# First version of a hand-synchronised DLRM tower: one-hot table lookups, row gathers, pairwise interactions and a three-layer MLP

A Trainium2 kernel in raw Bass, reviewed for correctness before it was run.

## The reference

~~~python
import numpy as np
import jax
import jax.numpy as jnp
def _softmax(x, axis=-1):
    return jax.nn.softmax(x, axis=axis)
def _gelu(x):
    return jax.nn.gelu(x, approximate=True)
def _silu(x):
    return jax.nn.silu(x)
def _sigmoid(x):
    return jax.nn.sigmoid(x)
def _layernorm(x, axis=-1, eps=1e-05):
    m = jnp.mean(x, axis=axis, keepdims=True)
    v = jnp.var(x, axis=axis, keepdims=True)
    return (x - m) / jnp.sqrt(v + eps)
def _scatter_add(tgt, idx, src, axis=0):
    return tgt.at[idx].add(src)
def _segment_sum(src, seg, n):
    return jax.ops.segment_sum(src, seg, n)
kernel_name = 'mk_dlrm_tower_d1_rec_r8_8aba16'
def setup_inputs(seed: int=0):
    np.random.seed(seed)
    _w = jnp.asarray
    def _rec_inputs():
        import jax
        import jax.numpy as jnp
        _tk = jax.random.key(seed)
        ids = jnp.stack([jax.random.randint(jax.random.fold_in(_tk, 200 + f), (512,), 0, v, jnp.int32) for f, v in enumerate([125000, 12500, 1250, 1000, 1000, 12500, 1250, 12500, 1250, 12500, 1250, 1000, 1000, 12500, 1250, 12500, 1000, 1000, 1250, 1000, 1000, 1250, 12500, 1000, 12500, 1000])], axis=1)
        tbl_0 = 0.05 * jax.random.normal(jax.random.fold_in(_tk, 500 + 0), (125000, 128), jnp.float32)
        tbl_1 = 0.05 * jax.random.normal(jax.random.fold_in(_tk, 500 + 1), (12500, 128), jnp.float32)
        tbl_2 = 0.05 * jax.random.normal(jax.random.fold_in(_tk, 500 + 2), (1250, 128), jnp.float32)
        tbl_3 = 0.05 * jax.random.normal(jax.random.fold_in(_tk, 500 + 3), (1000, 128), jnp.float32)
        tbl_4 = 0.05 * jax.random.normal(jax.random.fold_in(_tk, 500 + 4), (1000, 128), jnp.float32)
        tbl_5 = 0.05 * jax.random.normal(jax.random.fold_in(_tk, 500 + 5), (12500, 128), jnp.float32)
        tbl_6 = 0.05 * jax.random.normal(jax.random.fold_in(_tk, 500 + 6), (1250, 128), jnp.float32)
        tbl_7 = 0.05 * jax.random.normal(jax.random.fold_in(_tk, 500 + 7), (12500, 128), jnp.float32)
        tbl_8 = 0.05 * jax.random.normal(jax.random.fold_in(_tk, 500 + 8), (1250, 128), jnp.float32)
        tbl_9 = 0.05 * jax.random.normal(jax.random.fold_in(_tk, 500 + 9), (12500, 128), jnp.float32)
        tbl_10 = 0.05 * jax.random.normal(jax.random.fold_in(_tk, 500 + 10), (1250, 128), jnp.float32)
        tbl_11 = 0.05 * jax.random.normal(jax.random.fold_in(_tk, 500 + 11), (1000, 128), jnp.float32)
        tbl_12 = 0.05 * jax.random.normal(jax.random.fold_in(_tk, 500 + 12), (1000, 128), jnp.float32)
        tbl_13 = 0.05 * jax.random.normal(jax.random.fold_in(_tk, 500 + 13), (12500, 128), jnp.float32)
        tbl_14 = 0.05 * jax.random.normal(jax.random.fold_in(_tk, 500 + 14), (1250, 128), jnp.float32)
        tbl_15 = 0.05 * jax.random.normal(jax.random.fold_in(_tk, 500 + 15), (12500, 128), jnp.float32)
        tbl_16 = 0.05 * jax.random.normal(jax.random.fold_in(_tk, 500 + 16), (1000, 128), jnp.float32)
        tbl_17 = 0.05 * jax.random.normal(jax.random.fold_in(_tk, 500 + 17), (1000, 128), jnp.float32)
        tbl_18 = 0.05 * jax.random.normal(jax.random.fold_in(_tk, 500 + 18), (1250, 128), jnp.float32)
        tbl_19 = 0.05 * jax.random.normal(jax.random.fold_in(_tk, 500 + 19), (1000, 128), jnp.float32)
        tbl_20 = 0.05 * jax.random.normal(jax.random.fold_in(_tk, 500 + 20), (1000, 128), jnp.float32)
        tbl_21 = 0.05 * jax.random.normal(jax.random.fold_in(_tk, 500 + 21), (1250, 128), jnp.float32)
        tbl_22 = 0.05 * jax.random.normal(jax.random.fold_in(_tk, 500 + 22), (12500, 128), jnp.float32)
        tbl_23 = 0.05 * jax.random.normal(jax.random.fold_in(_tk, 500 + 23), (1000, 128), jnp.float32)
        tbl_24 = 0.05 * jax.random.normal(jax.random.fold_in(_tk, 500 + 24), (12500, 128), jnp.float32)
        tbl_25 = 0.05 * jax.random.normal(jax.random.fold_in(_tk, 500 + 25), (1000, 128), jnp.float32)
        _rk = jax.random.fold_in(_tk, 7)
        r_dense_features = -0.000520686 + 1.00062 * jax.random.normal(jax.random.fold_in(_rk, 101), (512, 128), jnp.float32)
        W_top1 = 0.0405887 * jax.random.normal(jax.random.fold_in(_tk, 801), (607, 512), jnp.float32)
        W_top2 = 0.0441942 * jax.random.normal(jax.random.fold_in(_tk, 802), (512, 256), jnp.float32)
        W_top3 = 0.0625 * jax.random.normal(jax.random.fold_in(_tk, 803), (256, 1), jnp.float32)
        b_top1 = jnp.zeros((512,), jnp.float32)
        b_top2 = jnp.zeros((256,), jnp.float32)
        return (r_dense_features, ids, tbl_0, tbl_1, tbl_2, tbl_3, tbl_4, tbl_5, tbl_6, tbl_7, tbl_8, tbl_9, tbl_10, tbl_11, tbl_12, tbl_13, tbl_14, tbl_15, tbl_16, tbl_17, tbl_18, tbl_19, tbl_20, tbl_21, tbl_22, tbl_23, tbl_24, tbl_25, W_top1, b_top1, W_top2, b_top2, W_top3)
    r_dense_features, ids, tbl_0, tbl_1, tbl_2, tbl_3, tbl_4, tbl_5, tbl_6, tbl_7, tbl_8, tbl_9, tbl_10, tbl_11, tbl_12, tbl_13, tbl_14, tbl_15, tbl_16, tbl_17, tbl_18, tbl_19, tbl_20, tbl_21, tbl_22, tbl_23, tbl_24, tbl_25, W_top1, b_top1, W_top2, b_top2, W_top3 = _rec_inputs()
    def _L0_rec_setup():
        import jax, jax.numpy as jnp
        import numpy as np
        F = 26
        B, D = (2048, 128)
        _IU0, _IU1 = np.triu_indices(F + 1, k=1)
        _IU0 = jnp.asarray(_IU0)
        _IU1 = jnp.asarray(_IU1)
        key = jax.random.key(seed)
        k1, k2 = jax.random.split(key)
        dense_features = jax.random.normal(k1, (B, D), dtype=jnp.float32)
        sparse_features = jax.random.normal(k2, (B, F, D), dtype=jnp.float32)
        return {'dense_features': dense_features, 'sparse_features': sparse_features}
    _L0_rec_all = _L0_rec_setup()
    _L0_rec_in = {k: v for k, v in _L0_rec_all.items() if k in ()}
    del _L0_rec_all
    return {'r_dense_features': r_dense_features, 'ids': ids, 'tbl_0': tbl_0, 'tbl_1': tbl_1, 'tbl_2': tbl_2, 'tbl_3': tbl_3, 'tbl_4': tbl_4, 'tbl_5': tbl_5, 'tbl_6': tbl_6, 'tbl_7': tbl_7, 'tbl_8': tbl_8, 'tbl_9': tbl_9, 'tbl_10': tbl_10, 'tbl_11': tbl_11, 'tbl_12': tbl_12, 'tbl_13': tbl_13, 'tbl_14': tbl_14, 'tbl_15': tbl_15, 'tbl_16': tbl_16, 'tbl_17': tbl_17, 'tbl_18': tbl_18, 'tbl_19': tbl_19, 'tbl_20': tbl_20, 'tbl_21': tbl_21, 'tbl_22': tbl_22, 'tbl_23': tbl_23, 'tbl_24': tbl_24, 'tbl_25': tbl_25, 'W_top1': W_top1, 'b_top1': b_top1, 'W_top2': W_top2, 'b_top2': b_top2, 'W_top3': W_top3}
def reference(r_dense_features, ids, tbl_0, tbl_1, tbl_2, tbl_3, tbl_4, tbl_5, tbl_6, tbl_7, tbl_8, tbl_9, tbl_10, tbl_11, tbl_12, tbl_13, tbl_14, tbl_15, tbl_16, tbl_17, tbl_18, tbl_19, tbl_20, tbl_21, tbl_22, tbl_23, tbl_24, tbl_25, W_top1, b_top1, W_top2, b_top2, W_top3):
    import jax
    import jax.numpy as jnp
    def _L0_rec_ref(dense_features, sparse_features):
        import jax, jax.numpy as jnp
        import numpy as np
        F = 26
        B, D = (2048, 128)
        _IU0, _IU1 = np.triu_indices(F + 1, k=1)
        _IU0 = jnp.asarray(_IU0)
        _IU1 = jnp.asarray(_IU1)
        combined = jnp.concatenate([dense_features[:, None, :], sparse_features], axis=1)
        interactions = jnp.einsum('bfd,bgd->bfg', combined, combined)
        interactions_flat = interactions[:, _IU0, _IU1]
        return jnp.concatenate([dense_features, interactions_flat], axis=1)
    e = jnp.stack([tbl_0[ids[:, 0]], tbl_1[ids[:, 1]], tbl_2[ids[:, 2]], tbl_3[ids[:, 3]], tbl_4[ids[:, 4]], tbl_5[ids[:, 5]], tbl_6[ids[:, 6]], tbl_7[ids[:, 7]], tbl_8[ids[:, 8]], tbl_9[ids[:, 9]], tbl_10[ids[:, 10]], tbl_11[ids[:, 11]], tbl_12[ids[:, 12]], tbl_13[ids[:, 13]], tbl_14[ids[:, 14]], tbl_15[ids[:, 15]], tbl_16[ids[:, 16]], tbl_17[ids[:, 17]], tbl_18[ids[:, 18]], tbl_19[ids[:, 19]], tbl_20[ids[:, 20]], tbl_21[ids[:, 21]], tbl_22[ids[:, 22]], tbl_23[ids[:, 23]], tbl_24[ids[:, 24]], tbl_25[ids[:, 25]]], axis=1)
    z = _L0_rec_ref(r_dense_features, e)
    z = z.reshape(z.shape[0], -1)
    h = jnp.concatenate([z, r_dense_features], axis=1)
    h = jnp.maximum(h @ W_top1 + b_top1, 0.0)
    h = jnp.maximum(h @ W_top2 + b_top2, 0.0)
    y = h @ W_top3
    return y
_drawn_inputs = setup_inputs
def setup_inputs(seed=0):
    import zlib
    import numpy as np
    out = dict(_drawn_inputs(seed))
    spreads = {'b_top1': (0.0, 0.1), 'b_top2': (0.0, 0.1)}
    factors = {}
    for name, (base, spread) in spreads.items():
        noise = np.random.default_rng([zlib.crc32(name.encode()), seed]).standard_normal(out[name].shape)
        drawn = base * np.exp(spread * noise) if base else spread * noise
        out[name] = jnp.asarray(drawn.astype(out[name].dtype))
    for name, factor in factors.items():
        out[name] = (out[name] * factor).astype(out[name].dtype)
    return out
~~~

## The kernel

A first version; none has passed the check yet.

The kernel computes the whole tower for 512 samples on one core. Eight 1000-row tables are looked up on the tensor engine as one-hot products in float32r, with each table split into a high and a low part. The other eighteen tables are gathered by indirect DMA and transposed. Each sample's 27 vectors are multiplied into a Gram block, four samples at a time in four column tiles, and the blocks are spread into `pairs` so that the first layer can contract them against a rearranged `W_top1`. The work runs over four tiles of 128 samples, with double-buffered PSUM and explicit semaphores between five engines.

~~~python
from contextlib import ExitStack
import concourse.bass as bass
from concourse import mybir
from concourse.alu_op_type import AluOpType as ALU
F32 = mybir.dt.float32
F32R = mybir.dt.float32r
I32 = mybir.dt.int32
ACT = mybir.ActivationFunctionType
P = 128
QUAD = 32
RING = 4
class Plan:
    LOOKED_UP = 8
    ROWS = 1000
    def __init__(self, table_rows):
        small = [f for f, rows in enumerate(table_rows) if rows == self.ROWS]
        self.by_product = small[:self.LOOKED_UP]
        self.gathered = [f for f in range(len(table_rows)) if f not in self.by_product]
        self.slots = [0] + [1 + f for f in self.gathered + self.by_product]
        self.n = len(self.slots)
        self.per_quad = -(-(self.n - 1) // 4)
    def pair_row(self, f, g):
        a, b = sorted((self.slots[f], self.slots[g]))
        return P + a * self.n - a * (a + 1) // 2 + (b - a - 1)
def build_tower(nc, plan, dense_t, gather_ids, product_ids, tables, w_pairs, W_top1, W_top2,
                b1_cols, b2_cols, w3_cols, out):
    D, B = dense_t.shape
    N1, N2 = W_top2.shape
    NT = B // P
    NG, NP = len(plan.gathered), len(plan.by_product)
    NV = plan.n
    J = plan.per_quad
    KR = next(k for k in range(P, 0, -1) if plan.ROWS % k == 0)
    KT = plan.ROWS // KR
    PER_BANK = 512 // P
    NB = -(-NG // PER_BANK)
    C1, C2 = N1 // P, N2 // P
    HALF = QUAD // 2
    assert D == P and NV <= QUAD and KT * KR == plan.ROWS and HALF * (NV - 1) <= 512 and C1 == 4
    turns = [[("turn", t, k) for k in range(NB)] for t in range(NT)]
    early = []
    waiting = list(turns[0])
    for n in range(NP):
        early.append(("lookup", n))
        if n >= 1 and waiting:
            early.append(waiting.pop(0))
    early += waiting
    def looked_up(n):
        return early.index(("lookup", n)) + 1
    with ExitStack() as ctx:
        def sb(name, shape, dt=F32):
            return ctx.enter_context(nc.sbuf_tensor(name, shape, dt))
        def ps(name, shape):
            return ctx.enter_context(nc.psum_tensor(name, shape, F32))
        def sem(name):
            return ctx.enter_context(nc.semaphore(name))
        ids_g = sb("ids_g", [P, NT * NG], I32)
        ids_p = sb("ids_p", [KR, RING, B], I32)
        raw = sb("raw", [KR, RING, KT * D])
        high = sb("high", [KR, 2, KT * D], F32R)
        low = sb("low", [KR, 2, KT * D], F32R)
        onehot = sb("onehot", [KR, 2 * KT, B], F32R)
        row_int = sb("row_int", [P, KT], I32)
        row_no = sb("row_no", [P, KT])
        ident = sb("ident", [P, P])
        rows = sb("rows", [P, NT, NG, D])
        dense = sb("dense", [D, B])
        vecs = sb("vecs", [D, B, NV])
        pairs = sb("pairs", [P, 2, J, P])
        wp = sb("wp", [P, J, N1])
        wd_ab = sb("wd_ab", [D, 2, N1])
        wd = sb("wd", [D, N1])
        w2 = sb("w2", [P, C1, N2])
        w3 = sb("w3", [P, C2])
        b1 = sb("b1", [P, C1])
        b2 = sb("b2", [P, C2])
        h1 = sb("h1", [P, 2, C1, P])
        h2 = sb("h2", [P, 2, C2, P])
        y = sb("y", [1, B])
        bank = [ps(f"bank{k}", [P, 512]) for k in range(2)]
        gram = [ps(f"gram{k}", [P, 2, 512]) for k in range(2)]
        topA = ps("topA", [P, 512])
        topB = ps("topB", [P, 512])
        ids_g_in = sem("ids_g_in")
        table_in = [sem(f"table_in{n}") for n in range(NP)]
        dense_in = sem("dense_in")
        wp_in = sem("wp_in")
        wd_in = sem("wd_in")
        small_in = sem("small_in")
        rows_in = [[sem(f"rows_in{t}_{k}") for k in range(NB)] for t in range(NT)]
        out_done = sem("out_done")
        ident_zeroed = sem("ident_zeroed")
        pairs_zeroed = sem("pairs_zeroed")
        ident_ready = sem("ident_ready")
        iota_done = sem("iota_done")
        row_no_ready = sem("row_no_ready")
        high_ready = sem("high_ready")
        low_ready = sem("low_ready")
        onehot_ready = sem("onehot_ready")
        bank_full = sem("bank_full")
        bank_copied = sem("bank_copied")
        dense_ready = sem("dense_ready")
        gram_ready = sem("gram_ready")
        pairs_act = sem("pairs_act")
        pairs_dve = sem("pairs_dve")
        l1a = sem("l1a")
        l1b = sem("l1b")
        h1a_ready = sem("h1a_ready")
        h1b_ready = sem("h1b_ready")
        l2_done = sem("l2_done")
        h2_ready = sem("h2_ready")
        l3_done = sem("l3_done")
        y_ready = sem("y_ready")
        block = ctx.enter_context(nc.Block())
        def spread(copy, t, i):
            for q in range(4):
                n = min(J, NV - 1 - J * q)
                src = gram[t % 2][QUAD * i:QUAD * i + NV, :, 0:HALF * (NV - 1)].rearrange(
                    "f k (c g) -> f k c g", g=NV - 1)[:, :, :, J * q:J * q + n]
                dst = pairs[QUAD * q:QUAD * q + NV, t % 2, 0:n, QUAD * i:QUAD * (i + 1)].rearrange(
                    "f j (k c) -> f k c j", k=2)
                last = copy(dst, src)
            return last
        @block.sync
        def _(sp):
            sp.dma_start(ids_g[:, :], gather_ids).then_inc(ids_g_in, 16)
            def table(n):
                if n >= RING:
                    sp.wait_ge(low_ready, n - RING + 1)
                    sp.wait_ge(onehot_ready, (n - RING + 1) * KT)
                sp.dma_start(raw[:, n % RING, :], tables[plan.by_product[n]].rearrange(
                    "(p k) d -> p (k d)", k=KT)).then_inc(table_in[n], 16)
                sp.dma_start(ids_p[:, n % RING, :], product_ids[n:n + 1, :].to_broadcast([KR, B])).then_inc(table_in[n], 16)
            def load_weights():
                sp.dma_start(wp[:, :, :], w_pairs).then_inc(wp_in, 16)
                sp.dma_start(w2[:, :, :], W_top2.rearrange("(c p) n -> p c n", p=P)).then_inc(small_in, 16)
                sp.dma_start(w3[:, :], w3_cols).then_inc(small_in, 16)
                sp.dma_start(b1[:, :], b1_cols).then_inc(small_in, 16)
                sp.dma_start(b2[:, :], b2_cols).then_inc(small_in, 16)
            table(0)
            table(1)
            sp.dma_start(dense[:, :], dense_t).then_inc(dense_in, 16)
            sp.dma_start(wd_ab[:, 0, :], W_top1[0:D, :]).then_inc(wd_in, 16)
            sp.dma_start(wd_ab[:, 1, :], W_top1[W_top1.shape[0] - D:, :]).then_inc(wd_in, 16)
            for n in range(2, NP):
                table(n)
                if n == RING - 1:
                    load_weights()
            sp.wait_ge(y_ready, NT)
            sp.dma_start(out, y[:, :]).then_inc(out_done, 16)
            sp.wait_ge(out_done, 16)
        @block.gpsimd
        def _(pool):
            pool.iota(row_int[:, :], pattern=[[1, KT]], base=0, channel_multiplier=KT).then_inc(iota_done, 1)
            pool.memset(ident[:, :], 0.0).then_inc(ident_zeroed, 1)
            pool.wait_ge(ident_zeroed, 1)
            pool.affine_select(out=ident[:, :], in_=ident[:, :], compare_op=ALU.not_equal, fill=1.0, base=0,
                               pattern=[[-1, P]], channel_multiplier=1).then_inc(ident_ready, 1)
            pool.wait_ge(ids_g_in, 16)
            for t in range(NT):
                for s, f in enumerate(plan.gathered):
                    pool.indirect_dma_start(
                        rows[:, t, s, :], None, tables[f],
                        bass.IndirectOffsetOnAxis(ap=ids_g[:, t * NG + s:t * NG + s + 1], axis=0),
                    ).then_inc(rows_in[t][s // PER_BANK], 16)
        @block.scalar
        def _(act):
            def split_high(n):
                act.wait_ge(table_in[n], 32)
                if n >= 2:
                    act.wait_ge(bank_full, looked_up(n - 2))
                act.activation(high[:, n % 2, :], raw[:, n % RING, :], ACT.Copy).then_inc(high_ready, 1)
            copied = [0]
            def copy_bank(item):
                m = copied[0]
                copied[0] += 1
                act.wait_ge(bank_full, m + 1)
                if item[0] == "lookup":
                    dst, src = vecs[:, :, 1 + NG + item[1]], bank[m % 2][:, :]
                else:
                    _, t, k = item
                    s = PER_BANK * k
                    n = min(PER_BANK, NG - s)
                    dst = vecs[:, t * P:(t + 1) * P, 1 + s:1 + s + n].rearrange("d b s -> d s b")
                    src = bank[m % 2][:, 0:n * P].rearrange("d (s b) -> d s b", s=n)
                act.activation(dst, src, ACT.Copy).then_inc(bank_copied, 1)
            def spread_act(t):
                act.wait_ge(gram_ready, t + 1)
                if t == 0:
                    act.wait_ge(pairs_zeroed, 1)
                if t >= 2:
                    act.wait_ge(l1b, t - 1)
                for i in (0, 1):
                    spread(lambda o, x: act.activation(o, x, ACT.Copy), t, i).then_inc(pairs_act, 1)
            def relu1(t):
                if t == 0:
                    act.wait_ge(small_in, 64)
                act.wait_ge(l1a, t + 1)
                if t >= 2:
                    act.wait_ge(l2_done, t - 1)
                for c in (0, 1):
                    act.activation(h1[:, t % 2, c, :], topA[:, c * P:(c + 1) * P], ACT.Relu,
                                   bias=b1[:, c:c + 1]).then_inc(h1a_ready, 1)
            def relu2(t):
                act.wait_ge(l2_done, t + 1)
                if t >= 2:
                    act.wait_ge(l3_done, t - 1)
                for c in range(C2):
                    act.activation(h2[:, t % 2, c, :], topA[:, 256 + c * P:256 + (c + 1) * P], ACT.Relu,
                                   bias=b2[:, c:c + 1]).then_inc(h2_ready, 1)
            split_high(0)
            split_high(1)
            for item in early:
                copy_bank(item)
                if item[0] == "lookup" and item[1] + 2 < NP:
                    split_high(item[1] + 2)
            for t in range(NT):
                spread_act(t)
                if t >= 1:
                    relu2(t - 1)
                if t + 1 < NT:
                    for item in turns[t + 1][:2]:
                        copy_bank(item)
                relu1(t)
                if t + 1 < NT:
                    for item in turns[t + 1][2:]:
                        copy_bank(item)
            relu2(NT - 1)
        @block.vector
        def _(dve):
            dve.memset(pairs[:, :, :, :], 0.0).then_inc(pairs_zeroed, 1)
            dve.wait_ge(iota_done, 1)
            dve.tensor_copy(row_no[:, :], row_int[:, :]).then_inc(row_no_ready, 1)
            dve.wait_ge(row_no_ready, 1)
            def compare(n, k):
                dve.tensor_scalar(onehot[:, (n % 2) * KT + k, :], ids_p[:, n % RING, :], row_no[0:KR, k:k + 1], None,
                                  ALU.is_equal).then_inc(onehot_ready, 1)
            for n in range(NP):
                dve.wait_ge(table_in[n], 32)
                if n >= 2:
                    dve.wait_ge(bank_full, looked_up(n - 2))
                compare(n, 0)
                dve.wait_ge(high_ready, n + 1)
                dve.tensor_tensor(low[:, n % 2, :], raw[:, n % RING, :], high[:, n % 2, :].bitcast(F32),
                                  ALU.subtract).then_inc(low_ready, 1)
                for k in range(1, KT):
                    compare(n, k)
                if n == 1:
                    dve.wait_ge(dense_in, 16)
                    dve.tensor_copy(vecs[:, :, 0], dense[:, :]).then_inc(dense_ready, 1)
                    dve.wait_ge(wd_in, 32)
                    dve.tensor_tensor(wd[:, :], wd_ab[:, 0, :], wd_ab[:, 1, :], ALU.add).then_inc(dense_ready, 1)
            def spread_dve(t):
                dve.wait_ge(gram_ready, t + 1)
                if t == 0:
                    dve.wait_ge(pairs_zeroed, 1)
                if t >= 2:
                    dve.wait_ge(l1b, t - 1)
                for i in (2, 3):
                    spread(lambda o, x: dve.tensor_copy(o, x), t, i).then_inc(pairs_dve, 1)
            def relu1(t):
                if t == 0:
                    dve.wait_ge(small_in, 64)
                dve.wait_ge(l1b, t + 1)
                if t >= 2:
                    dve.wait_ge(l2_done, t - 1)
                for c in (2, 3):
                    dve.tensor_scalar(h1[:, t % 2, c, :], topB[:, (c - 2) * P:(c - 1) * P], b1[:, c:c + 1], 0.0,
                                      ALU.add, ALU.max).then_inc(h1b_ready, 1)
            def copy_y(t):
                dve.wait_ge(l3_done, t + 1)
                dve.tensor_copy(y[0:1, t * P:(t + 1) * P], topB[0:1, 256:256 + P]).then_inc(y_ready, 1)
            for t in range(NT):
                spread_dve(t)
                if t >= 1:
                    copy_y(t - 1)
                relu1(t)
            copy_y(NT - 1)
        @block.tensor
        def _(pe):
            filled = [0]
            def fill_bank(item):
                m = filled[0]
                filled[0] += 1
                if m >= 2:
                    pe.wait_ge(bank_copied, m - 1)
                dst = bank[m % 2]
                if item[0] == "lookup":
                    n = item[1]
                    for k in range(KT):
                        pe.wait_ge(onehot_ready, n * KT + k + 1)
                        if k == 0:
                            pe.wait_ge(high_ready, n + 1)
                        hot = onehot[:, (n % 2) * KT + k, :]
                        pe.matmul(dst[:, :], high[:, n % 2, k * D:(k + 1) * D], hot, start=(k == 0), stop=False)
                        if k == 0:
                            pe.wait_ge(low_ready, n + 1)
                        last = pe.matmul(dst[:, :], low[:, n % 2, k * D:(k + 1) * D], hot, start=False,
                                         stop=(k == KT - 1))
                    last.then_inc(bank_full, 1)
                else:
                    _, t, k = item
                    s, n = PER_BANK * k, min(PER_BANK, NG - PER_BANK * k)
                    pe.wait_ge(rows_in[t][k], 16 * n)
                    for x in range(n):
                        last = pe.transpose(dst[:, x * P:(x + 1) * P], rows[:, t, s + x, :], ident[:, :])
                    last.then_inc(bank_full, 1)
            def make_gram(t, copied):
                pe.wait_ge(bank_copied, copied)
                if t == 0:
                    pe.wait_ge(dense_ready, 2)
                if t >= 2:
                    pe.wait_ge(pairs_act, 2 * (t - 1))
                    pe.wait_ge(pairs_dve, 2 * (t - 1))
                for c in range(QUAD):
                    for i in range(4):
                        b = t * P + QUAD * i + c
                        col = (c % HALF) * (NV - 1)
                        last = pe.matmul(gram[t % 2][QUAD * i:QUAD * i + NV, c // HALF, col:col + NV - 1],
                                         vecs[:, b, 0:NV], vecs[:, b, 1:NV], start=True, stop=True)
                last.then_inc(gram_ready, 1)
            def layer1(t):
                if t == 0:
                    pe.wait_ge(wp_in, 16)
                pe.wait_ge(pairs_act, 2 * (t + 1))
                pe.wait_ge(pairs_dve, 2 * (t + 1))
                if t >= 1:
                    pe.wait_ge(h2_ready, C2 * t)
                for c in range(C1):
                    if t >= 1 and c == 2:
                        pe.wait_ge(y_ready, t)
                    dst = (topA, topB)[c // 2][:, (c % 2) * P:(c % 2 + 1) * P]
                    n = slice(c * P, (c + 1) * P)
                    pe.matmul(dst, wd[:, n], dense[:, t * P:(t + 1) * P], start=True, stop=False)
                    for j in range(J):
                        last = pe.matmul(dst, wp[:, j, n], pairs[:, t % 2, j, :], start=False, stop=(j == J - 1))
                    if c == 1:
                        last.then_inc(l1a, 1)
                last.then_inc(l1b, 1)
            def layer2(t):
                pe.wait_ge(h1a_ready, 2 * (t + 1))
                pe.wait_ge(h1b_ready, 2 * (t + 1))
                for c2 in range(C2):
                    dst = topA[:, 256 + c2 * P:256 + (c2 + 1) * P]
                    for c in range(C1):
                        last = pe.matmul(dst, w2[:, c, c2 * P:(c2 + 1) * P], h1[:, t % 2, c, :], start=(c == 0),
                                         stop=(c == C1 - 1))
                last.then_inc(l2_done, 1)
            def layer3(t):
                pe.wait_ge(h2_ready, C2 * (t + 1))
                for c in range(C2):
                    last = pe.matmul(topB[0:1, 256:256 + P], w3[:, c:c + 1], h2[:, t % 2, c, :], start=(c == 0),
                                     stop=(c == C2 - 1))
                last.then_inc(l3_done, 1)
            pe.wait_ge(ident_ready, 1)
            for item in early:
                fill_bank(item)
            done = len(early)
            for t in range(NT):
                make_gram(t, done)
                if t == 0:
                    pe.wait_ge(small_in, 64)
                if t >= 1:
                    layer2(t - 1)
                if t + 1 < NT:
                    for item in turns[t + 1][:2]:
                        fill_bank(item)
                if t >= 1:
                    layer3(t - 1)
                layer1(t)
                if t + 1 < NT:
                    for item in turns[t + 1][2:]:
                        fill_bank(item)
                    done += NB
            layer2(NT - 1)
            layer3(NT - 1)
def kernel(**inputs):
    import numpy as np
    import concourse.bacc as bacc
    from concourse.bass_utils import run_bass_kernel_spmd
    dense = np.asarray(inputs["r_dense_features"])
    ids = np.asarray(inputs["ids"])
    B, F = ids.shape
    tables = [np.ascontiguousarray(inputs[f"tbl_{f}"]) for f in range(F)]
    plan = Plan([t.shape[0] for t in tables])
    W_top1 = np.ascontiguousarray(inputs["W_top1"])
    C1, C2 = inputs["b_top1"].shape[0] // P, inputs["b_top2"].shape[0] // P
    w_pairs = np.zeros((P, plan.per_quad, W_top1.shape[1]), W_top1.dtype)
    for g in range(1, plan.n):
        q, j = divmod(g - 1, plan.per_quad)
        for f in range(g):
            w_pairs[QUAD * q + f, j] = W_top1[plan.pair_row(f, g)]
    by_tile = ids.reshape(B // P, P, F).transpose(1, 0, 2)
    arrays = {
        "dense_t": np.ascontiguousarray(dense.T),
        "gather_ids": np.ascontiguousarray(by_tile[:, :, plan.gathered]).reshape(P, -1),
        "product_ids": np.ascontiguousarray(ids.T[plan.by_product]),
        "w_pairs": w_pairs,
        "W_top1": W_top1,
        "W_top2": np.ascontiguousarray(inputs["W_top2"]),
        "b1_cols": np.ascontiguousarray(np.asarray(inputs["b_top1"]).reshape(C1, P).T),
        "b2_cols": np.ascontiguousarray(np.asarray(inputs["b_top2"]).reshape(C2, P).T),
        "w3_cols": np.ascontiguousarray(np.asarray(inputs["W_top3"]).reshape(C2, P).T),
    }
    arrays |= {f"tbl_{f}": t for f, t in enumerate(tables)}
    nc = bacc.Bacc("TRN2", target_bir_lowering=False, num_devices=1)
    ap = {n: nc.dram_tensor(n, a.shape, mybir.dt.from_np(a.dtype), kind="ExternalInput").ap()
          for n, a in arrays.items()}
    y = nc.dram_tensor("y_out", (B, 1), F32, kind="ExternalOutput").ap()
    build_tower(nc, plan, ap["dense_t"], ap["gather_ids"], ap["product_ids"],
                [ap[f"tbl_{f}"] for f in range(F)], ap["w_pairs"], ap["W_top1"], ap["W_top2"],
                ap["b1_cols"], ap["b2_cols"], ap["w3_cols"], y.rearrange("b o -> o b"))
    r = run_bass_kernel_spmd(nc, [arrays], core_ids=[0])
    return r.results[0]["y_out"]
~~~

## The check

The check is the build for the chip, then a run in the instruction-level simulator with its race detector on. The run must end, and the outputs must be finite and agree with the reference within bounds. The ways it can end:

A. it passes
B. a data race: two accesses to the same memory (SBUF, PSUM or DRAM) that nothing orders, a PSUM bank conflict among them
C. a semaphore race: a wait that different increments can meet, or an increment or clear that is not ordered with a wait and can change what the wait sees
D. deadlock or hang: instructions wait on each other for ever, whether the build finds the cycle, the simulator stops, or the run times out
E. NaN or inf turns up in an output or on the way
F. wrong values: finite, but they differ from the reference by more than the check allows
G. a read of memory that was never written or still holds another tile's data, or an access out of bounds
H. the build refuses the kernel: no space, an operand or instruction that the hardware rules do not allow, or a check of the builder such as low-precision accumulation
I. the chip stops the program with an error

## The review, before the run

Sizes: NG=18, NP=8, NV=27, J=7, KR=125, KT=8, NB=5, NT=4, and `early` has 13 items.

**Space.** SBUF adds up to 208,768 bytes per partition. The Trainium skill's SBUF page gives about 208 KiB (212,992 bytes) usable, so it fits with about 4 KB spare. PSUM is 2 + 4 + 2 = 8 banks, exactly full. There are about 60 semaphores.

**`bank`.** The PE fills item m after `pe.wait_ge(bank_copied, m - 1)`, so item m-2 has been copied out. ACT copies after `bank_full, m + 1`. Both walk the same order. `make_gram` waits for 13, 18, 23 and 28, which equals the copies issued.

**`high`, `low`, `onehot`.** Reuse at n waits for `bank_full` ≥ `looked_up(n - 2)`, which is 1, 2, 4, 6, 8, 10 for n = 2..7. DVE's read of `high` is covered too, because that PE item waited for `low_ready`.

**`raw`, `ids_p`.** The ring of four is guarded by `low_ready, n - RING + 1` and `(n - RING + 1) * KT`. ACT's read of `raw` precedes the `low` subtraction through `high_ready`.

**`gram`.** Its two copies are reused only after `pairs_act` and `pairs_dve` reach 2(t-1). ACT reads quadrants 0 and 1 and DVE reads quadrants 2 and 3 of the same banks, with no order between them. The skill's PSUM page says that different quadrants of one bank may be accessed together.

**`topA`.**
- `layer2(t)` waits for `h1a_ready`, so ACT has finished reading columns 0:256.
- `layer1(t)` waits for `h2_ready, C2 * t`, so `relu2(t-1)` has finished.

**`topB`.**
- `layer3(t)` follows `layer2(t)`, which waited for `h1b_ready`.
- `layer1` waits for `y_ready, t` at `c == 2`, before it touches that bank.
- Groups sharing a bank run one after another, so no `start` clears an open group's bits.

**`pairs`, `h1`, `h2`.** Each is reused at t ≥ 2 behind `l1b`, `l2_done` and `l3_done` at t-1, which means the reader at t-2 is done. The memset covers partitions 27–31 of each quadrant and j = 5, 6 of the last one. ACT and DVE write disjoint columns.

**DMA counts.** `table_in[n]` 32, `wd_in` 32, `small_in` 64 and `rows_in` 16·n are each the full total. No partial wait on a shared semaphore exists.

**Deadlock.** DVE at n=4 waits for four full banks. That needs lookups 0–2 and the first gather turn, none of which needs DVE beyond n=2. In the main loop ACT runs `spread_act(t)`, `relu2(t-1)`, two copies, `relu1(t)`, three copies, and the PE produces their inputs in that order. `copy_y(t-1)` needs `layer3(t-1)`, which is issued before `layer1(t)`. No cycle was found.

**Layouts.**
- Partition p holds table rows 8p+k, and the iota gives 8p+k.
- `pair_row` matches `triu_indices` for n=27.
- `divmod(g - 1, per_quad)` matches the slice `J * q:J * q + n`.
- `wd` adds rows 0:128 and 479:607, the two places where the dense features enter.

**Reads.** Gram columns 416:512 and the idle partitions are never read. Every slot of `vecs` is filled: 0 dense, 1–18 gathered, 19–26 looked up.

**Numerics.** Ids below 1000 compare exactly in fp32. The high and low parts recover nearly the full mantissa, and everything else is fp32.

**Least trust.** The unordered but disjoint accesses come first: ACT and DVE on the `gram` banks, their column halves of `pairs`, and DVE's `vecs[:, :, 0]` beside ACT's strided writes. They are safe by byte and by quadrant, and only a coarser conflict test would object. Next is what the build may refuse: fp32 column tiles starting at partition 96, and a nearly full SBUF. The skill's TensorE page lists 96 among the legal starts.

Chances: A 0.68, B 0.10, C 0.02, D 0.03, E 0.01, F 0.04, G 0.02, H 0.09, I 0.01.

Forecast: A

## The result

The version passed the check.

## Why

The version passed its build and its simulator run in the only run shown. The rest is read from the code, and every slip below is not run.

**Reuse of `onehot`, `high` and `low`.** DVE and ACT overwrite the half used two lookups earlier only after `wait_ge(bank_full, looked_up(n - 2))`. `early` runs lookup 0, lookup 1, a gather turn, lookup 2, a gather turn, lookup 3, and so on. The waits for n = 2..7 are therefore 1, 2, 4, 6, 8, 10. A plain `n - 1` agrees at n = 2 and 3 and falls short at n = 4. There it gives 3, which the gather turn already meets, while the PE may still be reading lookup 2's half.

**`bank`.** `pe.wait_ge(bank_copied, m - 1)` means that item m-2 has left the bank. ACT walks `early` and then `turns` in the PE's order, so the counts keep their meaning. `make_gram(t, done)` waits for 13, 18, 23 and 28, all copies up to that tile.

**`gram` read by two engines.** ACT takes `for i in (0, 1)` and DVE takes `for i in (2, 3)`. The split is by source quadrant, so they never share a bank and a quadrant. A split by `q` would let both read the same quadrants of the same bank at once. The PE rewrites a copy at t >= 2 only behind `pairs_act` and `pairs_dve` at 2(t-1).

**`topB`.** It holds two layer-1 groups and the layer-3 result. Before the PE writes it again in `layer1`, it passes `pe.wait_ge(y_ready, t)` at `c == 2`. The wait on `pairs_dve` does not cover this, because DVE issues `spread_dve(t)` before `copy_y(t-1)`. Without the `y_ready` wait the PE could write the bank while DVE reads row 0 of it.

**`topA`.** `layer2` waits for `h1a_ready`, so the `relu1` reads are over. The `relu2` reads are over before `layer1(t)`, since the preceding `layer3(t-1)` already waits for `h2_ready` at C2·t. The equal wait in `layer1` repeats it.

**Groups within one bank.** In `layer1` the loop over `c` is outside the loop over `j`, so one group ends before the next `start=True`. With the loops swapped, the second `start` would clear the first group's written-bits and its next product would overwrite the sum.

**`pairs`.** `spread` never writes partitions 27–31 of a quadrant, nor j = 5, 6 of the last one, yet `layer1` contracts over all 128 partitions. The `memset`, with `pairs_zeroed`, keeps them zero. Zero weights in `w_pairs` would not help, because `layer1` would still read memory that was never written.

**DMA counts.** Every DMA semaphore is waited on at its full total: `table_in[n]` at 32, `small_in` at 64, `rows_in[t][k]` at `16 * n`. A partial wait on a shared semaphore could be met by a mixture of transfers.

**Numerics.** Ids below 1000 compare exactly in fp32. `low` is `raw` minus the rounded `high`, so the two products restore most of what rounding removed.

The evidence does not settle how large the remaining error was, how close the bounds were, whether `low` was needed for them, or whether the race detector separates quadrants of a bank.

## On a chip

The overlap of ACT and DVE on one `gram` bank is left to chip timing. The Trainium skill's page "PSUM — Partial Sum Buffer" reports that different quadrants of one bank ran clean on trn2, and the split over `i` in the code keeps to that. Nothing shown tells how chip rounding in the float32r products compares with the simulator's, and no chip run is shown.

## The review in hindsight

The forecast was right. What decided it was counting the waits with real numbers. The list 1, 2, 4, 6, 8, 10 for `looked_up(n - 2)` closed the reuse of the lookup buffers, and 13, 18, 23, 28 closed the Gram inputs that come through `bank`; slot 0 comes through `dense_ready`. The `topB` argument found the wait that carries the weight, `y_ready, t`, and placed it before the bank is touched.

Two points are right but thinner than they look. For `topA` the review credits the `h2_ready, C2 * t` wait in `layer1`. The PE has already passed the same value in `layer3(t-1)`, so that line is a repeat, and the review's conclusion stands without it. The review also says that the memset covers the unwritten parts of `pairs`, without saying that `layer1` reads them, which is why a read of never-written memory was a live risk there.

Its doubt about the `gram` bank shared by two engines was answered by the run, which raised no conflict; whether the quadrant split is the reason is not shown. The 0.09 on a refused build rested on the column tiles at partition 96 and on SBUF space. The SBUF sum of 208,768 bytes had already answered the second.

## What to carry to other kernels

When a buffer is reused behind a counter that several kinds of work increment, list the order of the work and compute each wait value; an index that fits the first trips can fall short once other items are interleaved. When two engines read one PSUM bank at once, check that the split is by 32-partition quadrant of the source, not of the destination. When a contraction runs over padded partitions, find the write that fills the padding, since zero weights do not excuse a read of memory that was never written.
